# A change to a kernel

A Trainium2 kernel in raw Bass. Each change is traced through the code before it is run; then its result is given, and at the end why.

## The inputs

The reference program's inputs, by name, type and shape:

~~~text
L0_attn_x: float32 [2, 1024, 128]
L0_attn_ln_w: float32 [128]
L0_attn_ln_b: float32 [128]
L0_attn_qkv_w: float32 [384, 128]
L0_attn_qkv_b: float32 [384]
L0_attn_out_w: float32 [128, 128]
L0_attn_out_b: float32 [128]
L0_ffn_gate_w: float32 [128, 64]
L0_ffn_gate_b: float32 [64]
L0_ffn_w1: float32 [64, 128, 512]
L0_ffn_b1: float32 [64, 512]
L0_ffn_w2: float32 [64, 512, 128]
L0_ffn_b2: float32 [64, 128]
L1_attn_W_rvk: float32 [384, 128]
L1_attn_W_out: float32 [128, 128]
L1_attn_time_decay: float32 [128]
L1_attn_time_first: float32 [128]
L1_ffn_Wg: float32 [128, 8]
L1_ffn_W1: float32 [8, 128, 256]
L1_ffn_b1: float32 [8, 256]
L1_ffn_W2: float32 [8, 256, 128]
L1_ffn_b2: float32 [8, 128]
~~~

## The kernel

This version passes the check below. Parts that the changes do not touch are left out, as marked.

~~~python
from contextlib import ExitStack
import concourse.bass as bass
from concourse import mybir
ALU = mybir.AluOpType
ACT = mybir.ActivationFunctionType
AX = mybir.AxisListType.X
F32 = mybir.dt.float32
F16 = mybir.dt.float16
BF16 = mybir.dt.bfloat16
U32 = mybir.dt.uint32
P = 128
D = 128
LN_EPS = 1e-5
NORM_EPS = 1e-12
NEG_BIG = -1e38
def build(nc, x_d, ln_w_d, ln_b_d, qkv_w_d, qkv_b_d, out_w_d, out_b_d, gate_w_d, gate_b_d, w1_d, b1_d, w2_d, b2_d,
          rvk_w_d, rout_w_d, decay_d, first_d, wg_d, mw1_d, mb1_d, mw2_d, mb2_d, out_d):
    B, N, _ = x_d.shape
    T = B * N
    NT = T // P
    CH = 4
    NC = NT // CH
    BLK = CH * P
    HEADS, HD = 16, 8
    HG = 4
    NHG = HEADS // HG
    NG = NC * NHG
    KT_TILES = N // P
    VW = 16
    E0, TOPK, CAP, H0 = w1_d.shape[0], 3, 64, w1_d.shape[2]
    SLOTS = E0 * CAP
    NPAIR = E0 // 2
    E1, H1 = mw1_d.shape[0], mw1_d.shape[2]
    HC0 = H0 // P
    HC1 = H1 // P
    SCALE = float(HD) ** 0.5
    RING = 4
    ROUNDS = NPAIR // RING
    MOE_FROM = NG - 1 - ROUNDS
    PBUF = 4
    x_v = x_d.rearrange("b n d -> (b n) d").rearrange("(t p) d -> p t d", p=P)
    out_v = out_d.rearrange("b n d -> (b n) d").rearrange("(t p) d -> p t d", p=P)
    slot_in = nc.dram_tensor("slot_in", [SLOTS, D], F32, kind="Internal").ap()
    slot_out = nc.dram_tensor("slot_out", [SLOTS, D], F32, kind="Internal").ap()
    with ExitStack() as ctx:
        def sb(name, shape, dt=F32):
            return ctx.enter_context(nc.sbuf_tensor(name, shape, dt))
        def sem(name):
            return ctx.enter_context(nc.semaphore(name))
        RA = sb("region_a", [P, 11776])
        RB = sb("region_b", [P, 20480])
        def carve(region, at, words, dt=F32):
            v = region[:, at:at + words]
            return v if dt == F32 else v.bitcast(dt)
        X = carve(RA, 0, 2048).rearrange("p (t d) -> p t d", d=D)
        QKA = carve(RA, 2048, 4096).rearrange("p (s t d) -> p s t d", s=2, d=D)
        KS = carve(RA, 6144, 1024, F16).rearrange("p (n w d) -> p n w d", w=4, d=HD)
        QS = carve(RA, 7168, 1024, F16).rearrange("p (n w d) -> p n w d", w=4, d=HD)
        LG = carve(RA, 8192, 1024).rearrange("p (t e) -> p t e", e=E0)
        TMP = carve(RA, 9216, 1024)
        EQ = carve(RA, 10240, 1536, BF16).rearrange("p (k t e) -> p k t e", k=TOPK, e=E0)
        RW = 2816
# ... lines 63 to 69 left out
        KT = carve(RB, 0, 4096, F16).rearrange("p (g n) -> p g n", g=NHG)
        QT = carve(RB, 4096, 4096, F16).rearrange("p (g n) -> p g n", g=NHG)
        VA = carve(RB, 8192, 4096).rearrange("p (t h w) -> p t h w", h=HEADS, w=VW)
        PR = carve(RB, 12288, 8192).rearrange("p (a j n) -> p a j n", a=PBUF, j=HG)
        HN = carve(RB, 12288, 2048).rearrange("p (t d) -> p t d", d=D)
        XNT = carve(RB, 14336, 1024).rearrange("p (a n) -> p a n", a=2)
        HT = carve(RB, 15360, 1024).rearrange("p (a n) -> p a n", a=2)
        YG = carve(RB, 0, 6144).rearrange("p (t k d) -> p t k d", k=TOPK, d=D)
        HS = carve(RB, 14336, 2048).rearrange("p (a c n) -> p a c n", a=2, c=HC1)
        wkv = [carve(RB, 6144 + 512 * i, 512) for i in range(16)]
        KX, VX, ER, D1, D2, PM, F1, F2, EV, NU, DE, T1, RWa, RWb, OTT, _ = wkv
        RWT = [RWa, RWb]
        BASE = sb("base", [P, NT, D])
        XN = sb("xn", [P, NT, D])
        ident = sb("ident", [P, P])
        ident16 = sb("ident16", [P, P], F16)
        before = sb("before", [P, P], BF16)
        ones = sb("ones", [P, P], BF16)
        iota_e = sb("iota_e", [P, E0])
        WL = TMP.rearrange("p (j n) -> p j n", n=P)
        WT = sb("w_cols", [P, 8, P])
        SMALL = sb("small_rows", [20, P])
        COL = sb("small_cols", [P, 20])
# ... lines 93 to 96 left out
        WG = sb("wg", [P, E1])
        MB2 = sb("mb2", [E1, D])
        ST = sb("bn", [P, NT, 6])
        MV = sb("mean_var", [P, NT, 2])
        SD = sb("std", [P, NT])
        RS = sb("rstd", [P, NT])
        NQ = sb("norm2", [P, 128])
        NS = sb("norm", [P, 128])
        MX = sb("top", [P, NT, 8])
        IX = sb("top_i", [P, NT, 8], U32)
        IXF = sb("top_if", [P, NT, TOPK])
        GE = sb("gates", [P, NT, TOPK])
        GS = sb("gate_sum", [P, NT])
        POS = sb("pos", [P, TOPK, NT])
        VAL = sb("valid", [P, TOPK, NT])
        SLF = sb("slot_f", [P, TOPK, NT])
        SLG = sb("slot_gather", [P, TOPK, NT], U32)
        SLS = sb("slot_scatter", [P, TOPK, NT], U32)
        MH = sb("mask_bf", [P, NT, E0], BF16)
        MPRE = sb("mask_prefix", [P, NT, E0], BF16)
        OH = sb("heads_out", [P, NC, CH, NHG, 32])
        OTs = sb("av_out", [P, 2, BLK])
        STG = sb("staged_kqv", [P, 4096])
        KST = carve(STG, 0, 1024, F16).rearrange("p (a n) -> p a n", a=2)
        QST = carve(STG, 1024, 2048, F16).rearrange("p (a j n) -> p a j n", a=2, j=HG)
        VST = carve(STG, 3072, 1024).rearrange("p (a s j w) -> p a s j w", a=2, s=KT_TILES, j=HG)
        HB = sb("h_rows", [P, RING, H0])
        BT = sb("slot_in_t", [P, RING * P])
        HTS = XN[:].rearrange("p (i t) d -> p i (t d)", i=RING)
        Y = sb("y", [P, RING, D])
        XN2 = carve(STG, 0, 512).rearrange("p (t d) -> p t d", d=D)
        XN2T = carve(STG, 512, 1024).rearrange("p (a n) -> p a n", a=2)
        GTT = carve(STG, 1536, 1024).rearrange("p (a n) -> p a n", a=2)
        G8 = sb("g8", [P, 2, CH, E1])
        L8 = sb("l8", [P, CH, E1])
        P8 = sb("p8", [P, CH, E1])
# ... lines 133 to 136 left out
        WDEC = sb("w_decay", [P, 1])
        PP, AA, BB = (HB[:].rearrange("p i n -> p (i n)")[:, (BLK + 1) * i:(BLK + 1) * (i + 1)] for i in range(3))
        NEGW = sb("neg_w", [P, 1])
        ps = [ctx.enter_context(nc.psum_tensor(f"bank{i}", [P, 512], F32)) if i > 3 else None for i in range(8)]
        S = ctx.enter_context(nc.psum_tensor("scores", [P, HG, 512], F32))
        for i in range(4):
            ps[i] = S[:, i]
        AV = ps[4]
        LNW, LNB, DECAY, FIRST = (COL[:, 16 + i:17 + i] for i in range(4))
# ... lines 146 to 159 left out
        def chain(eng, name):
            count = [0]
            def link(ins):
                count[0] += 1
                ins.then_inc(s[name], 1)
                eng.wait_ge(s[name], count[0])
            return link
        block = ctx.enter_context(nc.Block())
        @block.sync
        def _(sp):
# ... lines 170 to 181 left out
            def load_up(m, i):
                sp.dma_start(ring_w1[i], w1_d[bass.ds(2 * m, 2)].rearrange("e p h -> p e h")).then_inc(ring_in_a[i], 16)
                for e in range(2):
                    rows = slice(CAP * e, CAP * e + CAP)
                    sp.dma_start(ring_b1[i][rows, :], b1_d[bass.ds(2 * m + e, 1)].rearrange("a n -> (a n)").partition_broadcast(CAP)
                                 ).then_inc(ring_in_a[i], 16)
            def load_down(m, i):
                sp.dma_start(ring_w2[i].rearrange("p e c d -> p e (c d)"),
                             w2_d[bass.ds(2 * m, 2)].rearrange("e (p c) d -> p e (c d)", c=HC0)).then_inc(ring_in_b[i], 16)
                for e in range(2):
                    rows = slice(CAP * e, CAP * e + CAP)
                    sp.dma_start(ring_b2[rows, i, :], b2_d[bass.ds(2 * m + e, 1)].rearrange("a n -> (a n)").partition_broadcast(CAP)
                                 ).then_inc(ring_in_b[i], 16)
            def load_slots(m, i):
                sp.dma_start(ring_in[i], slot_in[bass.ds(P * m, P)]).then_inc(ring_in_x[i], 16)
            def store_y(G):
                sp.wait_ge(s["y_sb"], G + 1)
                sp.dma_start(slot_out[bass.ds(P * RING * G, P * RING)].rearrange("(i p) d -> p i d", p=P), Y[:]).then_inc(s["y_out"], 16)
            def next_in(G):
                sp.wait_ge(s["bt_ps"], G + 1)
                for i in range(RING):
                    load_slots(RING * G + (RING + i), i)
                for i in range(RING):
                    sp.wait_ge(s["h_sb"], RING * G + (i + 1))
                    load_up(RING * G + (RING + i), i)
            sp.wait_ge(s["slots_ready"], 1)
            sp.wait_ge(s["base_done"], 2)
            for i in range(RING):
                load_up(i, i)
                load_down(i, i)
            sp.wait_ge(s["scattered"], 16 * TOPK * NT)
            for i in range(RING):
                load_slots(i, i)
# ... lines 215 to 223 left out
            store_y(ROUNDS - 1)
            sp.dma_start(MW1, mw1_d.rearrange("e p h -> p e h")).then_inc(s["mw_in"], 16)
            sp.dma_start(MW2, mw2_d.rearrange("e (c p) d -> p e c d", p=P)).then_inc(s["mw_in"], 16)
            for c in range(NC):
                sp.wait_ge(s["acc_done"], E1 * (c + 1))
                sp.dma_start(out_v[:, CH * c:CH * c + CH, :], BASE[:, CH * c:CH * c + CH, :]).then_inc(out_done[c % 2], 16)
            for a in range(2):
                sp.wait_ge(out_done[a], 16 * NC // 2)
        @block.gpsimd
        def _(pool):
            link = chain(pool, "pool_chain")
            g = nc.gpsimd
            link(g.memset(ident[:], 0.0))
            g.affine_select(out=ident[:], in_=ident[:], compare_op=ALU.not_equal, fill=1.0, base=0,
                            pattern=[[-1, P]], channel_multiplier=1).then_inc(s["const_ready"], 1)
            g.memset(HB[:], 0.0).then_inc(s["zero_ready"], 1)
            link(g.memset(ident16[:], 0.0))
            g.affine_select(out=ident16[:], in_=ident16[:], compare_op=ALU.not_equal, fill=1.0, base=0,
                            pattern=[[-1, P]], channel_multiplier=1)
            g.memset(ones[:], 1.0)
            link(g.memset(before[:], 1.0))
            g.affine_select(out=before[:], in_=before[:], compare_op=ALU.is_gt, fill=0.0, base=0,
                            pattern=[[1, P]], channel_multiplier=-1)
            g.iota(iota_e[:], [[1, E0]], base=0, channel_multiplier=0, allow_small_or_imprecise_dtypes=True)
            link(g.memset(VA, 0.0))
            g.memset(VA[:, :, :, HD:HD + 1], 1.0)
            g.memset(QST, 0.0).then_inc(s["const_ready"], 1)
            pool.wait_ge(s["xn_ready"], 1)
            pool.wait_ge(s["c_in"], 64)
            g.tensor_tensor(BASE[:], X, XN[:], ALU.add).then_inc(s["base_done"], 1)
            pool.wait_ge(s["base_done"], 1)
            g.tensor_tensor(BASE[:], BASE[:], out_b[:].unsqueeze(1).to_broadcast([P, NT, D]), ALU.add).then_inc(s["base_done"], 1)
            for c in range(NC):
                pool.wait_ge(s["hi_ready"], c + 1)
                qa = QKA[:, 0, CH * c:CH * c + CH, :].rearrange("p t (h d) -> p (t h) d", d=HD)
                g.tensor_tensor(QS[:, :, 2:4, :], qa.unsqueeze(2).to_broadcast([P, CH * HEADS, 2, HD]), QS[:, :, 0:2, :],
                                ALU.subtract).then_inc(s["lo_q"], 1)
            pool.wait_ge(s["zeroed"], 32)
            pool.wait_ge(s["slots_ready"], 1)
            for k in range(TOPK):
                for t in range(NT):
                    g.indirect_dma_start(slot_in, bass.IndirectOffsetOnAxis(SLS[:, k, t:t + 1], 0), XN[:, t, :], None,
                                         bounds_check=SLOTS - 1, oob_is_err=False).then_inc(s["scattered"], 16)
            pool.wait_ge(s["y_out"], 16 * ROUNDS)
            pool.wait_ge(s["staged"], NG)
            for c in range(NC):
                for t in range(CH * c, CH * c + CH):
                    for k in range(TOPK):
                        g.indirect_dma_start(YG[:, t, k, :], None, slot_out, bass.IndirectOffsetOnAxis(SLG[:, k, t:t + 1], 0),
                                             bounds_check=SLOTS - 1, oob_is_err=True).then_inc(gathered[c], 16)
            for c in range(NC):
                pool.wait_ge(s["d_ready"], 4 * c + 1)
                if c:
                    pool.wait_ge(s["rw_ready"], c)
                g.tensor_tensor(D2, KX, PP[:, 1:BLK + 1], ALU.subtract).then_inc(s["pool_wkv"], 1)
                pool.wait_ge(s["d_ready"], 4 * c + 3)
                g.tensor_tensor(F1, PP[:, 0:BLK], PM, ALU.subtract).then_inc(s["pool_wkv"], 1)
                pool.wait_ge(s["d_exp"], 4 * c + 2)
                g.tensor_tensor(EV, D2, VX, ALU.mult).then_inc(s["pool_wkv"], 1)
                pool.wait_ge(s["d_exp"], 4 * c + 4)
                g.tensor_tensor(T1, F2, VX, ALU.mult).then_inc(s["pool_wkv"], 1)
        @block.scalar
        def _(act):
# ... lines 287 to 310 left out
            for c in range(NC):
# ... lines 312 to 327 left out
                a.activation(KT[:, :, BLK * c:BLK * c + BLK], S[:, 0:2].rearrange("p b n -> p (b n)").bitcast(F16)
                             .rearrange("p (g n) -> p g n", g=NHG), ACT.Copy).then_inc(s["kt_sb"], 1)
            a.activation(WDEC[:], DECAY, ACT.Exp).then_inc(s["decay_exp"], 1)
            def exps(n, st, first=False):
                for h in range(2):
                    act.wait_ge(s["qk_ready"], 2 * n + (h + 1))
                    if not first and h == 0:
                        act.wait_ge(s["av_done"], n - (PBUF - 1))
                    a.activation(PR[:, st % PBUF, 2 * h:2 * h + 2, :], S[:, 2 * h:2 * h + 2, :], ACT.Exp, scale=SCALE
                                 ).then_inc(s["exp_done"], 1)
            def gelus(G):
                for i in range(RING):
                    act.wait_ge(s["h_sb"], RING * G + (i + 1))
                    a.activation(HB[:, i], HB[:, i], ACT.Gelu).then_inc(s["gelu_done"], 1)
            for st in range(KT_TILES):
                exps(st, st, first=st < PBUF)
                if st == 6:
                    act.wait_ge(s["top_ready"], 1)
                    a.activation(GE[:], GE[:], ACT.Exp).then_inc(s["gexp_ready"], 1)
            with act.Fori(1, MOE_FROM) as g:
                for st in range(KT_TILES):
# ... lines 349 to 354 left out
            for st in range(KT_TILES):
                exps(KT_TILES * (NG - 1) + st, st)
            def sqrt2(c):
                act.wait_ge(s["var2_ready"], c + 1)
                a.activation(SD[:, 0:CH], MV[:, 0:CH, 1], ACT.Sqrt).then_inc(s["std2_ready"], 1)
            def before_norm(c):
                act.wait_ge(s["ot_ps"], c + 1)
                if c:
                    act.wait_ge(s["x1_ps"], c)
                a.activation(OTT, ps[6][:], ACT.Copy).then_inc(s["ot_sb"], 1)
            def after_norm(c):
                act.wait_ge(s["xn2t_ps"], c + 1)
                if c >= 2:
                    act.wait_ge(s["up2"], E1 * HC1 * (c - 1))
                a.activation(XN2T[:, c % 2], ps[6][:], ACT.Copy).then_inc(s["xn2t_sb"], 1)
            def rvk(c):
                if c:
                    act.wait_ge(s["rw_ready"], c)
                act.wait_ge(s["rvk_ps"], 3 * c + 1)
                a.activation(KX, ps[6][:], ACT.Copy).then_inc(s["rvk_sb"], 1)
                act.wait_ge(s["rvk_ps"], 3 * c + 2)
                a.activation(VX, ps[7][:], ACT.Copy).then_inc(s["rvk_sb"], 1)
                act.wait_ge(s["l8_ready"], c + 1)
                a.activation(P8[:], L8[:], ACT.Exp).then_inc(s["p8_exp"], 1)
                act.wait_ge(s["rvk_ps"], 3 * c + 3)
                a.activation(ER, ps[6][:], ACT.Exp, scale=-1.0).then_inc(s["rvk_sb"], 1)
            def gates_cols(c):
                act.wait_ge(s["gt_ps"], c + 1)
                a.activation(GTT[0:E1, c % 2], ps[7][0:E1], ACT.Copy).then_inc(s["gt_sb"], 1)
            def wkv_exps(c):
                act.wait_ge(s["d_ready"], 4 * c + 2)
                a.activation(D1, D1, ACT.Exp).then_inc(s["d_exp"], 1)
                act.wait_ge(s["pool_wkv"], 4 * c + 1)
                a.activation(D2, D2, ACT.Exp).then_inc(s["d_exp"], 1)
                act.wait_ge(s["pool_wkv"], 4 * c + 2)
                a.activation(F1, F1, ACT.Exp).then_inc(s["d_exp"], 1)
                act.wait_ge(s["d_ready"], 4 * c + 4)
                a.activation(F2, F2, ACT.Exp).then_inc(s["d_exp"], 1)
            def relus(c, e):
                for k in range(HC1):
                    n = HC1 * (E1 * c + e) + k
                    act.wait_ge(s["up2"], n + 1)
                    if E1 * c + e >= 2 and k == 0:
                        act.wait_ge(s["down2"], E1 * c + e - 1)
                    a.activation(HS[:, e % 2, k], ps[2 * (e % 2) + k][:], ACT.Relu, bias=COL[:, HC1 * e + k:HC1 * e + k + 1]
                                 ).then_inc(s["relu_done"], 1)
            before_norm(0)
            sqrt2(0)
            after_norm(0)
            rvk(0)
            gates_cols(0)
            for c in range(NC):
                for e in range(E1):
                    relus(c, e)
                    if e == 0:
                        wkv_exps(c)
                    if c + 1 < NC:
                        if e == 2:
                            before_norm(c + 1)
                            sqrt2(c + 1)
                        if e == 4:
                            after_norm(c + 1)
                        if e == 6:
                            rvk(c + 1)
                        if e == 7:
                            gates_cols(c + 1)
        @block.vector
        def _(dve):
            link = chain(dve, "dve_chain")
            v = nc.vector
            def normalise(src, dst, i, waits=False):
                for t in range(NT):
                    if waits and t % CH == 0:
                        dve.wait_ge(x_in[t // CH], 16)
                    last = v.bn_stats(ST[:, t, :], src[:, t, :])
# ... lines 430 to 440 left out
                if dst is not HN:
                    last.then_inc(s["xn_ready"], 1)
                    dve.wait_ge(s["xn_ready"], 1)
            normalise(X, XN, 0, waits=True)
            normalise(XN, HN, 1)
            dve.wait_ge(s["c_in"], 64)
# ... lines 447 to 492 left out
            def evacuate(g):
                dve.wait_ge(s["av_done"], KT_TILES * (g + 1))
                if g >= 2:
                    dve.wait_ge(s["ep_ps"], g - 1)
                v.tensor_copy(OTs[:, g % 2], AV[:]).then_inc(s["a_evac"], 1)
            def divide(g):
                dve.wait_ge(s["ep_ps"], g + 1)
                o = ps[7][:].rearrange("p (t j w) -> p t j w", t=CH, w=32)
                sums = NQ[:, 0:CH * HG].rearrange("p (t j) -> p t j", t=CH)
                link(v.reciprocal(sums, o[:, :, :, HD]))
                for t in range(CH):
                    last = v.tensor_tensor(OH[:, g // NHG, t, g % NHG, :].rearrange("p (j d) -> p j d", d=HD), o[:, t, :, 0:HD],
                                           sums[:, t, :].unsqueeze(2).to_broadcast([P, HG, HD]), ALU.mult)
                last.then_inc(s["ep_used"], 1)
# ... lines 507 to 552 left out
            def moe_in(G):
                dve.wait_ge(s["bt_ps"], G + 1)
                if G:
                    dve.wait_ge(s["up_done"], RING * G)
                v.tensor_copy(BT[:], ps[6][:]).then_inc(s["bt_sb"], 1)
            def moe_h(G, i):
                dve.wait_ge(s["up_done"], RING * G + i + 1)
                if G:
                    dve.wait_ge(s["htr_ps"], RING * (G - 1) + i + 1)
                dve.wait_ge(ring_in_a[i], 48 * (G + 1))
                v.tensor_tensor(HB[:, i], ps[5 + i % 2][:], ring_b1[i], ALU.add).then_inc(s["h_sb"], 1)
            def moe_cols(G):
                for i in range(RING):
                    dve.wait_ge(s["htr_ps"], RING * G + i + 1)
                    if i == 0 and G:
                        dve.wait_ge(s["down_done"], G)
                    v.tensor_copy(HTS[:, i], ps[5 + i % 2][:]).then_inc(s["htr_sb"], 1)
            def moe_y(G):
                dve.wait_ge(s["down_done"], G + 1)
                if G:
                    dve.wait_ge(s["y_out"], 16 * G)
                for i in range(RING):
                    dve.wait_ge(ring_in_b[i], 48 * (G + 1))
                v.tensor_tensor(Y[:], ps[7][:].rearrange("p (i d) -> p i d", d=D), ring_b2, ALU.add).then_inc(s["y_sb"], 1)
            for g in range(1, NG):
                G = g - MOE_FROM
# ... lines 579 to 594 left out
            divide(NG - 1)
            def combine(c):
                dve.wait_ge(gathered[c], 16 * TOPK * CH)
                for k in range(TOPK):
                    for t in range(CH * c, CH * c + CH):
                        last = v.scalar_tensor_tensor(BASE[:, t, :], YG[:, t, k, :], GE[:, t, k:k + 1], BASE[:, t, :], ALU.mult, ALU.add)
                    link(last)
            def x1_norm(c):
                chunk = slice(CH * c, CH * c + CH)
                dve.wait_ge(s["x1_ps"], c + 1)
                xs = BASE[:, chunk, :]
                v.tensor_tensor(xs, xs, ps[7][:].rearrange("p (t d) -> p t d", d=D), ALU.add).then_inc(s["x1_sb"], 1)
                dve.wait_ge(s["x1_sb"], c + 1)
                for t in range(CH):
                    last = v.bn_stats(ST[:, t, :], BASE[:, CH * c + t, :])
                link(last)
                for t in range(CH):
                    last = v.bn_aggr(MV[:, t, :], ST[:, t, :])
                link(last)
                v.tensor_scalar(MV[:, 0:CH, 1], MV[:, 0:CH, 1], LN_EPS, None, ALU.add).then_inc(s["var2_ready"], 1)
                dve.wait_ge(s["std2_ready"], c + 1)
                link(v.reciprocal(RS[:, 0:CH], SD[:, 0:CH]))
                if c:
                    dve.wait_ge(s["xn2t_ps"], c)
                for t in range(CH):
                    last = v.tensor_scalar(XN2[:, t, :], BASE[:, CH * c + t, :], MV[:, t, 0:1], RS[:, t:t + 1], ALU.subtract, ALU.mult)
                last.then_inc(s["xn2_ready"], 1)
            def gates(c):
                dve.wait_ge(s["lg2_ps"], c + 1)
                lg = ps[7][:, 0:CH * E1].rearrange("p (t e) -> p t e", e=E1)
                link(v.tensor_reduce(S4[:], lg, AX, ALU.max))
                v.tensor_tensor(L8[:], lg, S4[:].unsqueeze(2).to_broadcast([P, CH, E1]), ALU.subtract).then_inc(s["l8_ready"], 1)
                dve.wait_ge(s["p8_exp"], c + 1)
                link(v.tensor_reduce(S4[:], P8[:], AX, ALU.add))
                link(v.reciprocal(S4[:], S4[:]))
                link(v.tensor_tensor(P8[:], P8[:], S4[:].unsqueeze(2).to_broadcast([P, CH, E1]), ALU.mult))
                for t in range(CH):
                    last = v.max(M8[:, t, :], P8[:, t, :])
                link(last)
                for t in range(CH):
                    last = v.max_index(I8[:, t, :], M8[:, t, :], P8[:, t, :])
                link(last)
                link(v.tensor_copy(I8F[:], I8[:, :, 0:2]))
                g8 = G8[:, c % 2]
                iota = iota_e[:, 0:E1].unsqueeze(1).to_broadcast([P, CH, E1])
                v.tensor_tensor(g8, iota, I8F[:, :, 0:1].to_broadcast([P, CH, E1]), ALU.is_equal)
                link(v.tensor_tensor(L8[:], iota, I8F[:, :, 1:2].to_broadcast([P, CH, E1]), ALU.is_equal))
                link(v.tensor_tensor(g8, g8, L8[:], ALU.add))
                v.tensor_tensor(g8, g8, P8[:], ALU.mult).then_inc(s["g_ready"], 1)
            def time_mix(c):
                scan = v.tensor_tensor_scan
                dve.wait_ge(s["rvk_sb"], 3 * c + 3)
                for st, first in ((PP, NEG_BIG), (AA, 0.0), (BB, 0.0)):
                    if (c * BLK) % N == 0:
                        last = v.memset(st[:, 0:1], first)
                    else:
                        last = v.tensor_copy(st[:, 0:1], st[:, BLK:BLK + 1])
                link(last)
                now, new = slice(0, BLK), slice(1, BLK + 1)
                scan(PP[:, new], NEGW[:].to_broadcast([P, BLK]), KX, PP[:, 0:1], ALU.add, ALU.max).then_inc(s["d_ready"], 1)
                dve.wait_ge(s["d_ready"], 4 * c + 1)
                v.scalar_tensor_tensor(D1, PP[:, now], NEGW[:], PP[:, new], ALU.add, ALU.subtract).then_inc(s["d_ready"], 1)
                v.scalar_tensor_tensor(PM, KX, FIRST, PP[:, now], ALU.add, ALU.max).then_inc(s["d_ready"], 1)
                dve.wait_ge(s["d_ready"], 4 * c + 3)
                v.scalar_tensor_tensor(F2, KX, FIRST, PM, ALU.add, ALU.subtract).then_inc(s["d_ready"], 1)
            def time_mix_out(c):
                scan = v.tensor_tensor_scan
                now, new = slice(0, BLK), slice(1, BLK + 1)
                dve.wait_ge(s["d_exp"], 4 * c + 2)
                scan(BB[:, new], D1, D2, BB[:, 0:1], ALU.mult, ALU.add)
                dve.wait_ge(s["pool_wkv"], 4 * c + 3)
                link(scan(AA[:, new], D1, EV, AA[:, 0:1], ALU.mult, ALU.add))
                dve.wait_ge(s["d_exp"], 4 * c + 4)
                v.tensor_tensor(NU, F1, AA[:, now], ALU.mult)
                link(v.tensor_tensor(DE, F1, BB[:, now], ALU.mult))
                link(v.tensor_tensor(DE, DE, F2, ALU.add))
                dve.wait_ge(s["pool_wkv"], 4 * c + 4)
                v.tensor_tensor(NU, NU, T1, ALU.add)
                link(v.scalar_tensor_tensor(DE, ER, 1.0, DE, ALU.add, ALU.mult))
                link(v.reciprocal(DE, DE))
                if c >= 2:
                    dve.wait_ge(s["fin_ps"], c - 1)
                v.tensor_tensor(RWT[c % 2], NU, DE, ALU.mult).then_inc(s["rw_ready"], 1)
            def accumulate(c, e):
                dve.wait_ge(s["down2"], E1 * c + e + 1)
                for t in range(CH):
                    y = BASE[:, CH * c + t, :]
                    last = v.scalar_tensor_tensor(y, ps[4 + e % 2][:, D * t:D * t + D], G8[:, c % 2, t, e:e + 1], y, ALU.mult, ALU.add)
                last.then_inc(s["acc_done"], 1)
                dve.wait_ge(s["acc_done"], E1 * c + e + 1)
            def mixed(c):
                dve.wait_ge(s["fin_ps"], c + 1)
                xs = BASE[:, CH * c:CH * c + CH, :]
                v.tensor_tensor(xs, xs, ps[6][:].rearrange("p (t d) -> p t d", d=D), ALU.add).then_inc(s["fin_sb"], 1)
                dve.wait_ge(s["fin_sb"], c + 1)
            dve.wait_ge(s["decay_exp"], 1)
            link(v.tensor_scalar(NEGW[:], WDEC[:], -1.0, None, ALU.mult))
            combine(0)
            x1_norm(0)
            gates(0)
            for c in range(NC):
                time_mix(c)
                for e in range(E1):
                    accumulate(c, e)
                    if e == 0:
                        time_mix_out(c)
                    if e == 2:
                        mixed(c)
                    if c + 1 < NC:
                        if e == 1:
                            combine(c + 1)
                        if e == 2:
                            x1_norm(c + 1)
                        if e == 5:
                            gates(c + 1)
        @block.tensor
        def _(pe):
            mm, tr = nc.tensor.matmul, nc.tensor.transpose
# ... lines 713 to 719 left out
            def turn(c):
                for src, bank, done, freed in ((XN, c % 2, "xnt_ps", "xnt_sb"), (HN, 2 + c % 2, "hnt_ps", "ht_sb")):
                    if src is HN:
                        pe.wait_ge(s["hn_ready"], c + 1)
                    if c >= 2:
                        pe.wait_ge(s[freed], c - 1)
                    for j in range(CH):
                        last = tr(ps[bank][:, P * j:P * j + P], src[:, CH * c + j, :], ident[:])
                    last.then_inc(s[done], 1)
            def project(c):
                pe.wait_ge(s["ht_sb"], c + 1)
                for j in range(CH):
# ... lines 732 to 734 left out
                    mm(ps[4 + t % 3][:, 0:3 * D], HT[:, c % 2, P * j:P * j + P], WT[:, 0:3].rearrange("p j n -> p (j n)"),
                       start=True, stop=True).then_inc(s["qkv_ps"], 1)
                pe.wait_ge(s["xnt_sb"], c + 1)
                if c:
# ... lines 739 to 750 left out
            pe.wait_ge(s["const_ready"], 2)
            pe.wait_ge(s["ht_sb"], NC)
            for c in range(NC):
                for src, bank, lo, ready, done, freed in ((KS, 0, "lo_k", "hi_ready", "kt_ps", "kt_sb"),
# ... lines 755 to 765 left out
            def scores(n, st, a, h, first=False, new=None):
                if new is not None:
                    pe.wait_ge(s["staged"], new)
                if not first:
                    pe.wait_ge(s["exp_done"], 2 * n + (h - 1))
                for j in (2 * h, 2 * h + 1):
                    last = mm(S[:, j], KST[:, a, P * st:P * st + P], QST[:, a, j, :], start=True, stop=True)
                last.then_inc(s["qk_ready"], 1)
            def values(n, st, a, half, g=None):
                if half == 0:
                    pe.wait_ge(s["exp_done"], 2 * n + 2)
                    if g is not None:
                        pe.wait_ge(s["a_evac"], g)
                cols = slice(BLK // 2 * half, BLK // 2 * (half + 1))
                for j in range(HG):
                    last = mm(AV[32 * j:32 * j + VW, cols], VST[:, a, st, j, :], PR[:, st % PBUF, j, cols],
                              start=(st == 0 and half == 0), stop=(st == KT_TILES - 1), skip_group_check=True)
                if half:
                    last.then_inc(s["av_done"], 1)
            def tokens_out(g, a, y=None):
                pe.wait_ge(s["a_evac"], g)
                if y is not None:
                    pe.wait_ge(s["y_sb"], y)
                for t in range(CH):
                    last = tr(ps[7][:, P * t:P * t + P], OTs[:, 1 - a, P * t:P * t + P], ident[:])
                last.then_inc(s["ep_ps"], 1)
            def slots_in(G, first):
                for i in range(RING):
                    pe.wait_ge(ring_in_x[i], 16 * G + 16)
                if not first:
                    pe.wait_ge(s["htr_sb"], RING * G)
                for i in range(RING):
                    last = tr(ps[6][:, P * i:P * i + P], ring_in[i], ident[:])
                last.then_inc(s["bt_ps"], 1)
            def up(G, i):
                pe.wait_ge(ring_in_a[i], 48 * G + 48)
                pe.wait_ge(s["bt_sb"], G + 1)
                if i >= 2:
                    pe.wait_ge(s["h_sb"], RING * G + (i - 1))
                if i == 0:
                    pe.wait_ge(s["bt_sb"], G + 1)
                for e in range(2):
                    last = mm(ps[5 + i % 2][CAP * e:CAP * e + CAP, :], BT[:, P * i + CAP * e:P * i + CAP * e + CAP], ring_w1[i][:, e, :],
                              start=True, stop=True)
                last.then_inc(s["up_done"], 1)
            def hidden(G, i):
                pe.wait_ge(s["gelu_done"], RING * G + (i + 1))
                if i < 2:
                    pe.wait_ge(s["h_sb"], RING * G + (i + 3))
                else:
                    pe.wait_ge(s["htr_sb"], RING * G + (i - 1))
                cols = HB[:, i].rearrange("p (m c) -> p c m", c=HC0)
                for c in range(HC0):
                    last = tr(ps[5 + i % 2][:, P * c:P * c + P], cols[:, c, :], ident[:])
                last.then_inc(s["htr_ps"], 1)
            def down(G, g):
                pe.wait_ge(s["ep_used"], g)
                for i in range(RING):
                    pe.wait_ge(s["htr_sb"], RING * G + (i + 1))
                    pe.wait_ge(ring_in_b[i], 48 * G + 48)
                    for c in range(HC0):
                        for e in range(2):
                            last = mm(ps[7][CAP * e:CAP * e + CAP, D * i:D * i + D],
                                      HTS[:, i, P * c + CAP * e:P * c + CAP * e + CAP], ring_w2[i][:, e, c, :],
                                      start=(c == 0), stop=(c == HC0 - 1), skip_group_check=True)
                last.then_inc(s["down_done"], 1)
            def counts():
                pe.wait_ge(s["mask_ready"], 1)
                for h in range(2):
                    rows = slice(NT // 2 * h, NT // 2 * (h + 1))
                    mm(ps[5 + h][:], before[:], MH[:, rows, :].rearrange("p t e -> p (t e)"), start=True, stop=False)
                    last = mm(ps[5 + h][:], ones[:], MPRE[:, rows, :].rearrange("p t e -> p (t e)"), start=False, stop=True)
                last.then_inc(s["count_ready"], 1)
            def group(g, a, first=False, last=False, G=None, first_G=False, H=None, y=None, count=False):
                for st in range(KT_TILES):
# ... lines 841 to 865 left out
                    if G is not None:
# ... lines 867 to 878 left out
                        if 6 <= st <= 7:
                            hidden(G, st - 4)
            pe.wait_ge(s["kt_sb"], NC)
            pe.wait_ge(s["qt_sb"], NC)
            pe.wait_ge(s["lg_sb"], NC)
            scores(0, 0, 0, 0, first=True, new=1)
            scores(0, 0, 0, 1, first=True)
# ... lines 886 to 899 left out
            for half in range(2):
                values(KT_TILES * NG - 1, KT_TILES - 1, 1, half)
            tokens_out(NG, 0, y=ROUNDS)
            def attention_out(c):
                pe.wait_ge(s["ep_used"], NHG * (c + 1))
                if c:
                    pe.wait_ge(s["xn2t_sb"], c)
                for t in range(CH):
                    last = tr(ps[6][:, P * t:P * t + P], OH[:, c, t].rearrange("p g w -> p (g w)"), ident[:])
                last.then_inc(s["ot_ps"], 1)
                pe.wait_ge(s["ot_sb"], c + 1)
                if c:
                    pe.wait_ge(s["gt_sb"], c)
                else:
                    pe.wait_ge(s["ep_used"], NG)
                for t in range(CH):
                    last = mm(ps[7][:, P * t:P * t + P], OTT[:, P * t:P * t + P], WT[:, 3, :], start=True, stop=True)
                last.then_inc(s["x1_ps"], 1)
            def normed(c):
                pe.wait_ge(s["xn2_ready"], c + 1)
                for t in range(CH):
                    last = tr(ps[6][:, P * t:P * t + P], XN2[:, t, :], ident[:])
                last.then_inc(s["xn2t_ps"], 1)
            def mix_in(c):
                pe.wait_ge(s["xn2t_sb"], c + 1)
                for t in range(CH):
                    last = mm(ps[7][:, E1 * t:E1 * t + E1], XN2T[:, c % 2, P * t:P * t + P], WG[:], start=True, stop=True)
                last.then_inc(s["lg2_ps"], 1)
                for n, (j, bank) in enumerate(((6, 6), (5, 7), (4, 6))):
                    if n == 1:
                        pe.wait_ge(s["l8_ready"], c + 1)
                    if n == 2:
                        pe.wait_ge(s["rvk_sb"], 3 * c + 1)
                    mm(ps[bank][:], WT[:, j, :], XN2T[:, c % 2, :], start=True, stop=True).then_inc(s["rvk_ps"], 1)
            def gates_out(c):
                pe.wait_ge(s["g_ready"], c + 1)
                pe.wait_ge(s["rvk_sb"], 3 * c + 2)
                for t in range(CH):
                    last = tr(ps[7][0:E1, P * t:P * t + P], G8[:, c % 2, t, :], ident[:])
                last.then_inc(s["gt_ps"], 1)
            def up2(c, e):
                for k in range(HC1):
                    n = HC1 * (E1 * c + e) + k
                    if n >= 4:
                        pe.wait_ge(s["relu_done"], n - 3)
                    mm(ps[2 * (e % 2) + k][:], MW1[:, e, P * k:P * k + P], XN2T[:, c % 2, :], start=True, stop=True).then_inc(s["up2"], 1)
            def down2(c, e):
                n = E1 * c + e
                pe.wait_ge(s["relu_done"], HC1 * (n + 1))
                if n >= 2:
                    pe.wait_ge(s["acc_done"], n - 1)
                for t in range(CH):
                    for k in range(HC1):
                        last = mm(ps[4 + e % 2][:, D * t:D * t + D], HS[:, e % 2, k, P * t:P * t + P], MW2[:, e, k, :],
                                  start=(k == 0), stop=(k == HC1 - 1))
                last.then_inc(s["down2"], 1)
            def finish(c):
                pe.wait_ge(s["rw_ready"], c + 1)
                pe.wait_ge(s["gt_sb"], c + 1)
                pe.wait_ge(s["rvk_sb"], 3 * c + 3)
                for t in range(CH):
                    cols = slice(P * t, P * t + P)
                    mm(ps[6][:, cols], RWT[c % 2][:, cols], WT[:, 7, :], start=True, stop=False)
                    last = mm(ps[6][:, cols], GTT[0:E1, c % 2, cols], MB2[:], start=False, stop=True)
                last.then_inc(s["fin_ps"], 1)
            pe.wait_ge(s["l1_in"], 32)
            attention_out(0)
            normed(0)
            mix_in(0)
            gates_out(0)
            pe.wait_ge(s["mw_in"], 32)
            for c in range(NC):
                up2(c, 0)
                for e in range(E1):
                    if e + 1 < E1:
                        up2(c, e + 1)
                    down2(c, e)
                    if e == 1:
                        finish(c)
                    if c + 1 < NC:
                        if e == 2:
                            pe.wait_ge(s["fin_sb"], c + 1)
                            attention_out(c + 1)
                        if e == 4:
                            normed(c + 1)
                        if e == 5:
                            mix_in(c + 1)
                        if e == 7:
                            gates_out(c + 1)
_INS = ["L0_attn_x", "L0_attn_ln_w", "L0_attn_ln_b", "L0_attn_qkv_w", "L0_attn_qkv_b", "L0_attn_out_w", "L0_attn_out_b",
        "L0_ffn_gate_w", "L0_ffn_gate_b", "L0_ffn_w1", "L0_ffn_b1", "L0_ffn_w2", "L0_ffn_b2", "L1_attn_W_rvk", "L1_attn_W_out",
        "L1_attn_time_decay", "L1_attn_time_first", "L1_ffn_Wg", "L1_ffn_W1", "L1_ffn_b1", "L1_ffn_W2", "L1_ffn_b2"]
def kernel(**inputs):
# ... lines 993 to 997 left out
    for name in _INS:
        a = np.ascontiguousarray(inputs[name])
        arrays[f"in_{name}"] = a
        args.append(nc.dram_tensor(f"in_{name}", a.shape, mybir.dt.from_np(a.dtype), kind="ExternalInput").ap())
    args.append(nc.dram_tensor("out_0", inputs["L0_attn_x"].shape, F32, kind="ExternalOutput").ap())
# ... lines 1003 to 1005 left out
~~~

## The check

Each version is built for the chip and then run in the instruction-level simulator with its race detector on. The run must end, and the outputs must be finite and agree with the reference within bounds. A version can fail by a data race, a semaphore race, a deadlock, NaN or inf, wrong values, a read of memory that it has not written, or a refusal by the build. The simulator fills memory that was never written with NaN and refuses most reads of bytes that still belong to an earlier tile.

## Change 1, to the kernel above

~~~diff
--- before.py
+++ after.py
@@ -367,25 +367,27 @@
                 if c >= 2:
                     act.wait_ge(s["up2"], E1 * HC1 * (c - 1))
                 a.activation(XN2T[:, c % 2], ps[6][:], ACT.Copy).then_inc(s["xn2t_sb"], 1)
-            def rvk(c):
+            def keys(c):
                 if c:
                     act.wait_ge(s["rw_ready"], c)
                 act.wait_ge(s["rvk_ps"], 3 * c + 1)
                 a.activation(KX, ps[6][:], ACT.Copy).then_inc(s["rvk_sb"], 1)
+                act.wait_ge(s["l8_ready"], c + 1)
+                a.activation(P8[:], L8[:], ACT.Exp).then_inc(s["p8_exp"], 1)
+            def values_receptance(c):
                 act.wait_ge(s["rvk_ps"], 3 * c + 2)
                 a.activation(VX, ps[7][:], ACT.Copy).then_inc(s["rvk_sb"], 1)
-                act.wait_ge(s["l8_ready"], c + 1)
-                a.activation(P8[:], L8[:], ACT.Exp).then_inc(s["p8_exp"], 1)
                 act.wait_ge(s["rvk_ps"], 3 * c + 3)
                 a.activation(ER, ps[6][:], ACT.Exp, scale=-1.0).then_inc(s["rvk_sb"], 1)
             def gates_cols(c):
                 act.wait_ge(s["gt_ps"], c + 1)
                 a.activation(GTT[0:E1, c % 2], ps[7][0:E1], ACT.Copy).then_inc(s["gt_sb"], 1)
-            def wkv_exps(c):
+            def state_exps(c):
                 act.wait_ge(s["d_ready"], 4 * c + 2)
                 a.activation(D1, D1, ACT.Exp).then_inc(s["d_exp"], 1)
                 act.wait_ge(s["pool_wkv"], 4 * c + 1)
                 a.activation(D2, D2, ACT.Exp).then_inc(s["d_exp"], 1)
+            def output_exps(c):
                 act.wait_ge(s["pool_wkv"], 4 * c + 2)
                 a.activation(F1, F1, ACT.Exp).then_inc(s["d_exp"], 1)
                 act.wait_ge(s["d_ready"], 4 * c + 4)
@@ -401,23 +403,39 @@
             before_norm(0)
             sqrt2(0)
             after_norm(0)
-            rvk(0)
-            gates_cols(0)
-            for c in range(NC):
+            keys(0)
+            relus(0, 0)
+            values_receptance(0)
+            for c in range(NC):
+                x = c + 1
                 for e in range(E1):
-                    relus(c, e)
-                    if e == 0:
-                        wkv_exps(c)
-                    if c + 1 < NC:
+                    if e + 1 < E1:
+                        relus(c, e + 1)
+                    elif x < NC:
+                        relus(x, 0)
+                    if c == 0:
+                        if e == 0:
+                            gates_cols(0)
+                        if e == 1:
+                            state_exps(0)
                         if e == 2:
-                            before_norm(c + 1)
-                            sqrt2(c + 1)
+                            output_exps(0)
+                    if x < NC:
+                        if e == 0:
+                            before_norm(x)
+                        if e == 2:
+                            sqrt2(x)
+                        if e == 3:
+                            after_norm(x)
                         if e == 4:
-                            after_norm(c + 1)
+                            keys(x)
+                        if e == 5:
+                            values_receptance(x)
                         if e == 6:
-                            rvk(c + 1)
+                            state_exps(x)
+                            gates_cols(x)
                         if e == 7:
-                            gates_cols(c + 1)
+                            output_exps(x)
         @block.vector
         def _(dve):
             link = chain(dve, "dve_chain")
@@ -612,6 +630,7 @@
                     last = v.bn_aggr(MV[:, t, :], ST[:, t, :])
                 link(last)
                 v.tensor_scalar(MV[:, 0:CH, 1], MV[:, 0:CH, 1], LN_EPS, None, ALU.add).then_inc(s["var2_ready"], 1)
+            def x1_scale(c):
                 dve.wait_ge(s["std2_ready"], c + 1)
                 link(v.reciprocal(RS[:, 0:CH], SD[:, 0:CH]))
                 if c:
@@ -619,11 +638,12 @@
                 for t in range(CH):
                     last = v.tensor_scalar(XN2[:, t, :], BASE[:, CH * c + t, :], MV[:, t, 0:1], RS[:, t:t + 1], ALU.subtract, ALU.mult)
                 last.then_inc(s["xn2_ready"], 1)
-            def gates(c):
+            def gates_in(c):
                 dve.wait_ge(s["lg2_ps"], c + 1)
                 lg = ps[7][:, 0:CH * E1].rearrange("p (t e) -> p t e", e=E1)
                 link(v.tensor_reduce(S4[:], lg, AX, ALU.max))
                 v.tensor_tensor(L8[:], lg, S4[:].unsqueeze(2).to_broadcast([P, CH, E1]), ALU.subtract).then_inc(s["l8_ready"], 1)
+            def gates(c):
                 dve.wait_ge(s["p8_exp"], c + 1)
                 link(v.tensor_reduce(S4[:], P8[:], AX, ALU.add))
                 link(v.reciprocal(S4[:], S4[:]))
@@ -657,13 +677,15 @@
                 v.scalar_tensor_tensor(PM, KX, FIRST, PP[:, now], ALU.add, ALU.max).then_inc(s["d_ready"], 1)
                 dve.wait_ge(s["d_ready"], 4 * c + 3)
                 v.scalar_tensor_tensor(F2, KX, FIRST, PM, ALU.add, ALU.subtract).then_inc(s["d_ready"], 1)
-            def time_mix_out(c):
+            def time_mix_states(c):
                 scan = v.tensor_tensor_scan
-                now, new = slice(0, BLK), slice(1, BLK + 1)
+                new = slice(1, BLK + 1)
                 dve.wait_ge(s["d_exp"], 4 * c + 2)
                 scan(BB[:, new], D1, D2, BB[:, 0:1], ALU.mult, ALU.add)
                 dve.wait_ge(s["pool_wkv"], 4 * c + 3)
                 link(scan(AA[:, new], D1, EV, AA[:, 0:1], ALU.mult, ALU.add))
+            def time_mix_out(c):
+                now = slice(0, BLK)
                 dve.wait_ge(s["d_exp"], 4 * c + 4)
                 v.tensor_tensor(NU, F1, AA[:, now], ALU.mult)
                 link(v.tensor_tensor(DE, F1, BB[:, now], ALU.mult))
@@ -676,6 +698,8 @@
                     dve.wait_ge(s["fin_ps"], c - 1)
                 v.tensor_tensor(RWT[c % 2], NU, DE, ALU.mult).then_inc(s["rw_ready"], 1)
             def accumulate(c, e):
+                if e == 0:
+                    dve.wait_ge(s["g_ready"], c + 1)
                 dve.wait_ge(s["down2"], E1 * c + e + 1)
                 for t in range(CH):
                     y = BASE[:, CH * c + t, :]
@@ -691,22 +715,38 @@
             link(v.tensor_scalar(NEGW[:], WDEC[:], -1.0, None, ALU.mult))
             combine(0)
             x1_norm(0)
+            x1_scale(0)
+            gates_in(0)
             gates(0)
             for c in range(NC):
-                time_mix(c)
+                x = c + 1
                 for e in range(E1):
                     accumulate(c, e)
-                    if e == 0:
-                        time_mix_out(c)
-                    if e == 2:
+                    if c == 0:
+                        if e == 0:
+                            time_mix(0)
+                        if e == 1:
+                            time_mix_states(0)
+                        if e == 2:
+                            time_mix_out(0)
+                    if x < NC:
+                        if e == 0:
+                            combine(x)
+                        if e == 1:
+                            x1_norm(x)
+                        if e == 2:
+                            x1_scale(x)
+                        if e == 4:
+                            gates_in(x)
+                        if e == 5:
+                            gates(x)
+                            time_mix(x)
+                        if e == 6:
+                            time_mix_states(x)
+                        if e == 7:
+                            time_mix_out(x)
+                    if e == (2 if c else 7):
                         mixed(c)
-                    if c + 1 < NC:
-                        if e == 1:
-                            combine(c + 1)
-                        if e == 2:
-                            x1_norm(c + 1)
-                        if e == 5:
-                            gates(c + 1)
         @block.tensor
         def _(pe):
             mm, tr = nc.tensor.matmul, nc.tensor.transpose
@@ -900,13 +940,16 @@
             for half in range(2):
                 values(KT_TILES * NG - 1, KT_TILES - 1, 1, half)
             tokens_out(NG, 0, y=ROUNDS)
-            def attention_out(c):
+            def attention_cols(c):
                 pe.wait_ge(s["ep_used"], NHG * (c + 1))
                 if c:
-                    pe.wait_ge(s["xn2t_sb"], c)
+                    pe.wait_ge(s["rvk_sb"], 3 * c)
+                if c >= 2:
+                    pe.wait_ge(s["fin_sb"], c - 1)
                 for t in range(CH):
                     last = tr(ps[6][:, P * t:P * t + P], OH[:, c, t].rearrange("p g w -> p (g w)"), ident[:])
                 last.then_inc(s["ot_ps"], 1)
+            def attention_out(c):
                 pe.wait_ge(s["ot_sb"], c + 1)
                 if c:
                     pe.wait_ge(s["gt_sb"], c)
@@ -917,20 +960,24 @@
                 last.then_inc(s["x1_ps"], 1)
             def normed(c):
                 pe.wait_ge(s["xn2_ready"], c + 1)
+                if c >= 2:
+                    pe.wait_ge(s["fin_sb"], c)
                 for t in range(CH):
                     last = tr(ps[6][:, P * t:P * t + P], XN2[:, t, :], ident[:])
                 last.then_inc(s["xn2t_ps"], 1)
-            def mix_in(c):
+            def rvk(c, j, bank):
+                mm(ps[bank][:], WT[:, j, :], XN2T[:, c % 2, :], start=True, stop=True).then_inc(s["rvk_ps"], 1)
+            def logits_keys(c):
                 pe.wait_ge(s["xn2t_sb"], c + 1)
                 for t in range(CH):
                     last = mm(ps[7][:, E1 * t:E1 * t + E1], XN2T[:, c % 2, P * t:P * t + P], WG[:], start=True, stop=True)
                 last.then_inc(s["lg2_ps"], 1)
-                for n, (j, bank) in enumerate(((6, 6), (5, 7), (4, 6))):
-                    if n == 1:
-                        pe.wait_ge(s["l8_ready"], c + 1)
-                    if n == 2:
-                        pe.wait_ge(s["rvk_sb"], 3 * c + 1)
-                    mm(ps[bank][:], WT[:, j, :], XN2T[:, c % 2, :], start=True, stop=True).then_inc(s["rvk_ps"], 1)
+                rvk(c, 6, 6)
+            def values_receptance(c):
+                pe.wait_ge(s["l8_ready"], c + 1)
+                rvk(c, 5, 7)
+                pe.wait_ge(s["rvk_sb"], 3 * c + 1)
+                rvk(c, 4, 6)
             def gates_out(c):
                 pe.wait_ge(s["g_ready"], c + 1)
                 pe.wait_ge(s["rvk_sb"], 3 * c + 2)
@@ -963,29 +1010,41 @@
                     last = mm(ps[6][:, cols], GTT[0:E1, c % 2, cols], MB2[:], start=False, stop=True)
                 last.then_inc(s["fin_ps"], 1)
             pe.wait_ge(s["l1_in"], 32)
+            attention_cols(0)
             attention_out(0)
             normed(0)
-            mix_in(0)
-            gates_out(0)
+            logits_keys(0)
             pe.wait_ge(s["mw_in"], 32)
-            for c in range(NC):
-                up2(c, 0)
+            up2(0, 0)
+            values_receptance(0)
+            for c in range(NC):
+                x = c + 1
                 for e in range(E1):
                     if e + 1 < E1:
                         up2(c, e + 1)
+                    elif x < NC:
+                        up2(x, 0)
                     down2(c, e)
-                    if e == 1:
+                    if c == 0 and e == 0:
+                        gates_out(0)
+                    if x < NC:
+                        if e == 0:
+                            attention_cols(x)
+                        if e == 1:
+                            attention_out(x)
+                    if e == 2 and c:
                         finish(c)
-                    if c + 1 < NC:
-                        if e == 2:
-                            pe.wait_ge(s["fin_sb"], c + 1)
-                            attention_out(c + 1)
+                    if x < NC:
+                        if e == 3:
+                            normed(x)
                         if e == 4:
-                            normed(c + 1)
+                            logits_keys(x)
                         if e == 5:
-                            mix_in(c + 1)
-                        if e == 7:
-                            gates_out(c + 1)
+                            values_receptance(x)
+                        if e == 6:
+                            gates_out(x)
+                    if e == 7 and c == 0:
+                        finish(0)
 _INS = ["L0_attn_x", "L0_attn_ln_w", "L0_attn_ln_b", "L0_attn_qkv_w", "L0_attn_qkv_b", "L0_attn_out_w", "L0_attn_out_b",
         "L0_ffn_gate_w", "L0_ffn_gate_b", "L0_ffn_w1", "L0_ffn_b1", "L0_ffn_w2", "L0_ffn_b2", "L1_attn_W_rvk", "L1_attn_W_out",
         "L1_attn_time_decay", "L1_attn_time_first", "L1_ffn_Wg", "L1_ffn_W1", "L1_ffn_b1", "L1_ffn_W2", "L1_ffn_b2"]
~~~

### Trace

1. Hunks in order.
 - ACT: `rvk` becomes `keys` (KX, P8) and `values_receptance` (VX, ER). `wkv_exps` becomes `state_exps` and `output_exps`. The loop runs `relus` one expert ahead, the next chunk's work moves earlier, and chunk 0's leftovers enter the loop.
 - DVE: `x1_norm` is split off from `x1_scale`, `gates` from `gates_in`, and `time_mix_states` from `time_mix_out`. `accumulate` gains a `g_ready` wait. `mixed(c)` sits at e=2 for c>0 and at e=7 for c=0.
 - PE: `attention_cols`, `attention_out`, `logits_keys` and `values_receptance` are separate, with new waits on `rvk_sb` and `fin_sb`. `finish(0)` goes to c=0, e=7; the others go to e=2. Banks 6 and 7 are reordered.
 - No hunk touches sync or gpsimd.

2. Sizes. X has 2048 words in rows of 128, so NT=16, NC=4 and BLK=512. HS gives HC1=2. E1 is 8, as the e==7 stages and COL's 16 bias columns show. VST gives KT_TILES=8, so N=1024.

3. Can the start deadlock? ACT `keys(0)` needs `rvk_ps` 1 and `l8_ready` 1. PE `logits_keys(0)` gives the first, and DVE `gates_in(0)` follows `lg2_ps`. PE then issues `up2(0,0)` and `values_receptance(0)`, which waits for `l8_ready` 1 and `rvk_sb` 1. ACT runs `relus(0,0)` and writes VX and ER. DVE `gates(0)` has `p8_exp` 1. Then PE `down2(0,0)` has `relu_done` 2. Nothing is circular.

4. Middle trips of c=0.
 - e=0: PE `gates_out(0)` has `g_ready` 1 and `rvk_sb` 2. `attention_cols(1)` has `rvk_sb` 3. DVE runs `time_mix(0)` after `rvk_sb` 3.
 - e=1: ACT `state_exps(0)` has `d_ready` 2 and `pool_wkv` 1. PE `attention_out(1)` needs `ot_sb` 2 and `gt_sb` 1, both from ACT at e=0.
 - e=2: `output_exps(0)` reaches `d_exp` 4, so DVE gives `rw_ready` 1.
 - e=3, 4: `normed(1)` has `xn2_ready` 2. `keys(1)` has `rw_ready` 1 and `l8_ready` 2, the latter after `accumulate(0,4)`. That accumulate needs `down2` 5, and PE issues it before `logits_keys(1)`.
 - e=5, 6: `gates(1)` precedes PE `gates_out(1)`, and `time_mix(1)` has `rvk_sb` 6.
 - e=7: PE runs `up2(1,0)`, `down2(0,7)` (`relu_done` 16) and `finish(0)`. DVE then meets `fin_ps` 1 in `mixed(0)`.
 Trip c=0 ends with no cycle.

5. Bank 6: can `finish(0)` overwrite receptance of chunk 1 before ER reads it? PE writes `rvk(1, 4, 6)` at e=5. `finish(0)` asks only for `rvk_sb` 3, and `gates_out(1)` only for 5; the ER read is number 6. Between them, however, `down2(0,7)` waits for `relu_done` 16. ACT issues `relus(0,7)` at e=6, after `values_receptance(1)` at e=5. ACT's queue is strict FIFO by the Trainium skill's PSUM page, and count 16 comes from a later ACT instruction. The order is indirect but holds.

6. Bank 6 in chunk 1. `attention_cols(2)` waits for `rvk_sb` 6 and `fin_sb` 1, so `mixed(0)` has read the bank. `attention_out(2)` waits for `ot_sb` 3 before `finish(1)` at e=2. `normed(2)` waits for `fin_sb` 2, given by `mixed(1)` at e=2. For c=3, `attention_cols(3)` asks `fin_sb` 2 and `normed(3)` asks 3, after `finish(2)`. These close. In the last chunk x is 4, so `finish(3)` at e=2 and the remaining experts alone run; `rw_ready` 4 came at c=2, e=7.

7. Bank 7 and SBUF reuse. The logits overwrite x1 after `xn2t_sb`, which descends from `x1_sb`. The value product waits for `l8_ready`, and the gate transpose for `rvk_sb` 3c+2. `attention_out(c)` waits for `gt_sb` c. XN2T slot 0 is rewritten by `after_norm(2)` only at `up2` 16. RWT slot 0 waits for `fin_ps` 1 in `time_mix_out(2)`. KX, VX and ER of chunk 1 are written after `keys(1)` saw `rw_ready` 1. G8 alternates by `c % 2`, and `gates(2)` at c=1, e=5 comes after every accumulate of chunk 0.

8. BASE: who reads it after `mixed`? The only final reader is sync:
 `sp.wait_ge(s["acc_done"], E1 * (c + 1))`, then `sp.dma_start(out_v[...], BASE[:, CH * c:CH * c + CH, :])`.
 For c=1..3, `mixed(c)` runs at e=2. It waits for `fin_sb`, and five accumulates follow, so count 8(c+1) implies the write is done. For c=0 the condition `e == (2 if c else 7)` puts `mixed(0)` after `accumulate(0, 7)` in that trip. `accumulate(0, 7)` raises `acc_done` to 8. That opens sync's wait for c=0, and the DMA reads BASE tiles 0 to 3.

9. Does anything hold that DMA until `fin_sb` 1? After `acc_done` 8, DVE runs `time_mix_out(1)`, which waits for `d_exp` 8 and `pool_wkv` 8. Then `mixed(0)` waits for `fin_ps` 1 and writes `v.tensor_tensor(xs, xs, ps[6]..., ALU.add)` on BASE tiles 0 to 3. Sync waits on neither `fin_sb` nor `fin_ps`. Its earlier work, `store_y(ROUNDS - 1)` and the MW loads, must be issued for PE's `mw_in` 32, so sync is already at this wait. No semaphore links the DMA read to the DVE write in either direction. `mixed(0)` does not wait on `out_done`.

10. Correction to a tempting closure: `accumulate` waits on its own `acc_done` before DVE goes on, but that orders DVE with itself only. The DMA's completion goes to `out_done[0]`, which only sync waits on, at the end. In the old order `mixed(0)` ran at e=2, before counts 4 to 8, so the same sync wait covered it. The diff moved the last writer past the signal.

11. Weighing. No cycle was found, and the PSUM orders close, the indirect one of step 5 included. The store of chunk 0 reads BASE while `mixed(0)` may write it, on every schedule unordered. If the simulated DMA copied early, the time-mix output would also be missing from chunk 0 and the values would be wrong. The race detector meets the unordered pair first. The forecast is a data race on BASE tiles 0 to 3, between sync's output DMA and the DVE addition in `mixed(0)`.

Verdict before the run: it fails with a data race (chance of passing: 3 in 100).

### Result

The version failed with a data race.

~~~text
RaceCondition: Single-core race (core 0)
WRITE(base) without proper synchronization with prior op READ(base) that updates out_done0 to 16, but this WRITE only waited on out_done0 >= 0. The prior op is SDMA packets on HWDGE queue of SP (qSPDynamicHW) engines 0,1,2,3,4,5,6,7,8,9,10,11,12,13,14,15 (#245 on engine 0).
Prior Instruction I-356 :  SP DMACopy wait:S[acc_done]>=8 out=[dt.float32@out_0_set:[[128, 128], [16384, 4], [1, 128]]] in=[dt.float32@base_set:[[2048, 128], [128, 4], [1, 128]]] queue=qSPDynamicHW mode=Copy oob_is_err=True cce_op=AluOpType.bypass single_packet=False ant_dge_precooked=True  update:S[out_done0]+=16
Current Instruction I-2551 : DVE TensorTensor wait:S[fin_ps]>=1 out=[dt.float32@base_set:[[2048, 128], [1, 512]]] in=[dt.float32@base_set:[[2048, 128], [1, 512]], dt.float32@bank6_set:[[512, 128], [1, 512]]] op=AluOpType.add  update:S[fin_sb]++1
~~~

## Trying a fix

Steps 8 and 9 found this fault. The prior I-356 is sync's chunk-0 store, released by acc_done 8. The current I-2551 is the addition in mixed(0), which waited for fin_ps 1 and out_done0 >= 0 only. The store has to wait for fin_sb as well.

~~~diff
--- before.py
+++ after.py
@@ -227,4 +227,5 @@
             for c in range(NC):
                 sp.wait_ge(s["acc_done"], E1 * (c + 1))
+                sp.wait_ge(s["fin_sb"], c + 1)
                 sp.dma_start(out_v[:, CH * c:CH * c + CH, :], BASE[:, CH * c:CH * c + CH, :]).then_inc(out_done[c % 2], 16)
             for a in range(2):
~~~

The addition in mixed(c) raises fin_sb to c + 1, so each store follows both writers of its chunk. Sync issues nothing that the other engines still need after the MW loads, so the wait closes no cycle. Later fin_sb increments follow DVE's own wait on the earlier count. A second fault could hide after I-2551, in the chunk 1 to 3 trips, but their bank 6 and bank 7 counts close on recount. Chance of passing: 91 in 100.

The patched version passed the check.

The pass confirms that the store of chunk 0 lacked the `fin_sb` order; the patched version was not run on a chip. The patch cures the fault, and the store now carries the final sum. It gives up only the early start of that store: for chunks 1 to 3, `acc_done` 8(c+1) already follows `mixed(c)`. "both writers of its chunk" is too few: Pool's two first additions, `combine` and `x1_norm` write BASE there too.

## Why change 1 failed

The rule comes from the message and the code: the read of a DMA that sync issues and another engine's write of the same bytes need an order made by semaphore waits, direct or through other engines. Before the change `mixed(c)` ran at e=2, ahead of counts 8c+4 to 8c+8, so the count that opened the store covered it. A chip would be harmed too (not run): the Trainium skill's overview calls unsynchronised access a real hazard, and the store can leave without chunk 0's time-mix term.

The trace in hindsight. The forecast was right. Steps 8 and 9 decided it: they followed BASE to its last reader in the untouched sync block and looked for a wait in both directions. Step 10 rightly refused the DVE self-wait as cover.

The patched version keeps the new order of stages, so its pass supports the closures of steps 3 to 7, the indirect bank 6 order of step 5 included, under the simulator only.

To carry over. When a change moves the last write of a buffer to a later place in its engine's order, list every reader that needs that write, those in blocks the diff leaves alone too, and check that each one's wait counts an event that proves that write complete, such as its own increment or that of a later compute instruction of its engine, in every trip, special first trips included.
